# A change to a kernel

A Trainium2 kernel in raw Bass. Each change is traced through the code before it is run; then its result is given, and at the end why.

## The inputs

From the reference program:

~~~python
kernel_name = 'mk_flamingo_gated_d1_seqx_r4_957b65'
~~~

The reference program's inputs, by name, type and shape:

~~~text
x: float32 [4, 512, 512]
ctx_2048: float32 [4, 1601, 512]
g_xattn: float32 [1]
g_ffn: float32 [1]
L0_xattn_q_w: float32 [512, 512]
L0_xattn_q_b: float32 [512]
L0_xattn_k_w: float32 [512, 512]
L0_xattn_k_b: float32 [512]
L0_xattn_v_w: float32 [512, 512]
L0_xattn_v_b: float32 [512]
L0_xattn_k_img_w: float32 [512, 512]
L0_xattn_k_img_b: float32 [512]
L0_xattn_v_img_w: float32 [512, 512]
L0_xattn_v_img_b: float32 [512]
L0_xattn_o_w: float32 [512, 512]
L0_xattn_o_b: float32 [512]
L0_xattn_norm_q_w: float32 [512]
L0_xattn_norm_k_w: float32 [512]
L0_xattn_norm_k_img_w: float32 [512]
L0_ffn_w_gate: float32 [512, 8]
L0_ffn_w_gate_up: float32 [8, 512, 512]
L0_ffn_w_down: float32 [8, 256, 512]
L0_ffn_w_sh_gate_up: float32 [512, 2048]
L0_ffn_w_sh_down: float32 [1024, 512]
~~~

## The kernel

This version passes the check below. Parts that the changes do not touch are left out, as marked.

~~~python
import numpy as np
from contextlib import ExitStack
import concourse.bass as bass
from concourse import mybir
F32 = mybir.dt.float32
F32R = mybir.dt.float32r
U32 = mybir.dt.uint32
ACT = mybir.ActivationFunctionType
ALU = mybir.AluOpType
AX = mybir.AxisListType
NB = 4
D = 512
LQ = 512
NTXT, NIMG = 1344, 257
NK = NTXT + NIMG
NKP = NK + 1
NKT = 13
SCALE = 1.0 / float(np.sqrt(np.float32(32.0)))
NE = 8
class Queue:
    def __init__(self, eng, sem):
        self.eng, self.sem, self.n, self.seen = eng, sem, 0, {}
    def wait(self, *handles):
        for h in handles:
            if h is not None and self.seen.get(h[0].name, 0) < h[1]:
                self.eng.wait_ge(*h)
                self.seen[h[0].name] = h[1]
    def do(self, fn, *waits, mark=True):
        self.wait(*waits)
        ins = fn(self.eng)
        if mark:
            ins.then_inc(self.sem, 1)
            self.n += 1
            return (self.sem, self.n)
        return None
    def dma(self, slot, fn, *waits):
        self.wait(*waits)
        fn(self.eng).then_inc(slot.sem, 16)
        slot.n += 16
        return (slot.sem, slot.n)
class Slot:
    def __init__(self, sem):
        self.sem, self.n = sem, 0
class Banks:
    def __init__(self, banks):
        self.banks, self.at, self.readers = banks, 0, [[] for _ in banks]
    def take(self):
        i = self.at % len(self.banks)
        self.at += 1
        r, self.readers[i] = self.readers[i], []
        return self.banks[i], i, r
    def read_by(self, i, handle):
        self.readers[i].append(handle)
def flamingo_program(nc, ap):
    ctx = ExitStack()
    with ctx:
        def sem(name):
            return ctx.enter_context(nc.semaphore(name))
        PE, DVE, ACTQ, POOL, SP = (Queue(e, sem(n)) for e, n in (
            (nc.tensor, "c_pe"), (nc.vector, "c_dve"), (nc.scalar, "c_act"), (nc.gpsimd, "c_pool"), (nc.sync, "c_sp")))
        slots = []
        def slot(name):
            slots.append(Slot(sem(name)))
            return slots[-1]
        def sb(stack, name, shape, dt):
            return stack.enter_context(nc.sbuf_tensor(name, shape, dt))
        ps = ctx.enter_context(nc.psum_tensor("ps", [128, 8, 512], F32))
        KHd = nc.dram_tensor("KHd", (NB, D, NKP), F32).ap()
        KLd = nc.dram_tensor("KLd", (NB, D, NKP), F32).ap()
        Vd = nc.dram_tensor("Vd", (NB, NK, D), F32).ap()
        QHd = nc.dram_tensor("QHd", (NB, D, LQ), F32).ap()
        QLd = nc.dram_tensor("QLd", (NB, D, LQ), F32).ap()
        def barrier():
            h = [(q.sem, q.n) for q in (PE, DVE, ACTQ, POOL) if q.n] + [(s.sem, s.n) for s in slots if s.n]
            for q in (PE, DVE, ACTQ, POOL, SP):
                q.wait(*h)
        def three(out, ah, al, bh, bl, first, last, *waits):
            PE.do(lambda e: e.matmul(out, ah, bh, start=first, stop=False), *waits, mark=False)
            PE.do(lambda e: e.matmul(out, ah, bl, start=False, stop=False), mark=False)
            return PE.do(lambda e: e.matmul(out, al, bh, start=False, stop=last), mark=last)
        ident = sb(ctx, "ident", [128, 128], F32)
        acc = sb(ctx, "acc", [128, 16, D], F32)
        tg = sb(ctx, "tg", [128, 2], F32)
        gin = sb(ctx, "gin", [128, 2], F32)
        st3 = sb(ctx, "st3", [128, 16, 12], F32)
        h_st3 = {}
# ... lines 87 to 92 left out
        Kst = [sb(ctx, "Kst0", [128, 4, NKP], F32R)]
        Qst = [sb(ctx, "Qst0", [128, 4, LQ], F32R)]
        kflat = Kst[0][:].rearrange("p a b -> p (a b)")
        def in_kst0(at, k, n):
            return kflat[:, at:at + k * n].rearrange("p (k n) -> p k n", k=k)
# ... lines 98 to 103 left out
        QB, QNW, KB, KNW, VB, KIB, KINW, VIB = range(8)
        Whs = sb(p1, "Whs", [128, 4, 4, D], F32R)
        Wls = sb(p1, "Wls", [128, 4, 4, D], F32R)
        WQ, WK, WV, WKI, WVI = range(5)
# ... lines 108 to 113 left out
        kf = sb(p1, "kf", [128, 4, D], F32)
        lnst = sb(p1, "lnst", [128, 16, 4], F32)
        vf = sb(p1, "vf", [128, 2, D], F32)
        junk = sb(p1, "junk", [128, D], F32)
        sth = sb(p1, "sth", [128, 2, 4, 258], F32R)
        stl = sb(p1, "stl", [128, 2, 4, 258], F32R)
        xn = sb(p1, "xn", [128, 2, D], F32)
        st = sb(p1, "st", [128, 8, 8], F32)
        bst = sb(p1, "bst", [128, 4, 6], F32)
        s_ob = slot("s_ob")
        s_b, s_x, s_x0, s_w = slot("s_b"), slot("s_x"), slot("s_x0"), slot("s_w")
        s_raw = [slot(f"s_raw{i}") for i in range(2)]
        s_st = [slot(f"s_st{i}") for i in range(2)]
        s_v = [slot(f"s_v{i}") for i in range(2)]
        xv = ap["x"].rearrange("b (t p) d -> p (b t) d", p=128)
        h_x = [SP.dma(s_x0, lambda e: e.dma_start(acc[:, 0:4, :], xv[:, 0:4, :]))]
        wsplit, wfree = {}, None
        def fetch_w(name):
            return SP.dma(s_w, lambda e: e.dma_start(wraw, ap[name].rearrange("(k p) o -> p k o", p=128)), wfree)
        def split_w(w, h):
            nonlocal wfree
            hh = ACTQ.do(lambda e: e.activation(Wh[w], wraw, ACT.Copy), h)
            wfree = DVE.do(lambda e: e.tensor_sub(Wl[w], wraw, Wh[w].bitcast(F32)), h, hh)
            wsplit[w] = (hh, wfree)
        split_w(WQ, fetch_w("q_wT"))
        names = ["q_b", "norm_q_w", "k_b", "norm_k_w", "v_b", "k_img_b", "norm_k_img_w", "v_img_b"]
        for i, n in enumerate(names):
            h_bias = SP.dma(s_b, lambda e: e.dma_start(bias[:, i, :], ap[n].partition_broadcast(128)))
        h_x += [SP.dma(s_x, lambda e: e.dma_start(acc[:, 4:16, :], xv[:, 4:16, :]))] * 3
        later_w = [(WK, "k_wT"), (WV, "v_wT"), (WKI, "k_img_wT"), (WVI, "v_img_wT")]
        ra = Banks([0, 1])
        mm, tr = Banks(range(2, 6)), Banks(range(6, 8))
        nst = 0
        st_last = [None] * 8
        def rms_root(src, rows, row_wait):
            nonlocal nst
            r = nst % 8
            nst += 1
            a = ACTQ.do(lambda e: e.activation(junk[:rows], src, ACT.Square, accum_out=st[:rows, r, 0:1]),
                        row_wait, st_last[r], (ACTQ.sem, ACTQ.n))
            b_ = DVE.do(lambda e: e.tensor_scalar(st[:rows, r, 1:2], st[:rows, r, 0:1], 1.0 / D, 1e-6, ALU.mult, ALU.add), a)
            return r, ACTQ.do(lambda e: e.activation(st[:rows, r, 2:3], st[:rows, r, 1:2], ACT.Sqrt), b_)
        def rms_scale(src, rows, root, parts):
            r, c = root
            d = DVE.do(lambda e: e.reciprocal(st[:rows, r, 3:4], st[:rows, r, 2:3]), c)
            for p0, p1_, nw in parts:
                h = DVE.do(lambda e: e.scalar_tensor_tensor(src[p0:p1_], src[p0:p1_], st[p0:p1_, r, 3:4], bias[p0:p1_, nw, :], ALU.mult, ALU.mult), d)
            st_last[r] = h
            return h
        kf_free, vf_free = [None] * 4, [None] * 2
        st_free = [[] for _ in range(2)]
        nkf = nvf = 0
        def transposed(src, rows, src_wait, hi, lo, dst_waits, extra=False):
            bank, i, free = tr.take()
            for g in range(4):
                h = PE.do(lambda e, g=g: e.transpose(ps[:, bank, g * 128:g * 128 + rows], src[:, g * 128:g * 128 + 128], ident[:rows, :rows]),
                          src_wait, h_id, *free, mark=(g == 3))
            v = ps[:, bank, :].rearrange("p (g s) -> p g s", g=4)[:, :, 0:rows]
            a = ACTQ.do(lambda e: e.activation(hi, v, ACT.Copy), h, *dst_waits)
            d = DVE.do(lambda e: e.tensor_sub(lo, v, hi.bitcast(F32)), a, *dst_waits)
            tr.read_by(i, a)
            tr.read_by(i, d)
            return a, d, h
        xn_free = [None] * 2
# ... lines 178 to 180 left out
        def finish_q(b, t, slot3, hnorm):
            s, c0 = (t // 2) % 2, 128 * (t % 2)
            a, d, ht = transposed(kf[:, slot3, :], 128, hnorm, sth[:, s, :, c0:c0 + 128], stl[:, s, :, c0:c0 + 128], st_free[s])
            kf_free[slot3] = ht
            q_done.extend([a, d])
            if t % 2:
                for src, dst in ((sth, QHd), (stl, QLd)):
                    st_free[s] = [SP.dma(s_st[s], lambda e, src=src, dst=dst: e.dma_start(
                        dst[b].rearrange("(k p) s -> p k s", p=128)[:, :, 256 * s:256 * s + 256], src[:, s, :, 0:256].bitcast(F32)), *q_done)]
                q_done.clear()
        h_ln = {}
        def ln_stats(b):
            for k in range(4 * b, 4 * b + 4):
                a = DVE.do(lambda e: e.bn_stats(bst[:, k % 4, :], acc[:, k, :]), h_x[b])
            for k in range(4 * b, 4 * b + 4):
                a = DVE.do(lambda e: e.bn_aggr(lnst[:, k, 0:2], bst[:, k % 4, :]), a)
            v = lnst[:, 4 * b:4 * b + 4, :]
            a = DVE.do(lambda e: e.tensor_scalar(v[:, :, 2], v[:, :, 1], 1e-5, None, ALU.add), a)
            c = ACTQ.do(lambda e: e.activation(v[:, :, 3], v[:, :, 2], ACT.Sqrt), a)
            h_ln[b] = DVE.do(lambda e: e.reciprocal(v[:, :, 2], v[:, :, 3]), c)
        h_xn, h_xT, roots, scaled, h_q1 = {}, {}, {}, {}, {}
        KF = {}
# ... lines 203 to 244 left out
        NG = 4 * NB
        kst_free = [[] for _ in range(2)]
        qst_free = [[] for _ in range(2)]
        vg_free = [[] for _ in range(2)]
        h_k, h_q, h_v = {}, {}, {}
        def load_group(G, *waits):
            b, g, s = G // 4, G % 4, G % 2
            rows = slice(128 * g, 128 * g + 128)
            def head_rows(d):
                return d[b, rows, :].rearrange("(j p) s -> p j s", p=32)
            def load_k(jp):
                for p0, d in ((0, KHd), (32, KHd), (64, KLd)):
                    h_k[G, jp] = SP.dma(s_k2[s][jp], lambda e: e.dma_start(
                        Kst[s][p0:p0 + 32, 2 * jp:2 * jp + 2, :].bitcast(F32), head_rows(d)[:, 2 * jp:2 * jp + 2, :]), *kst_free[s], *waits)
            load_k(0)
            for p0, d in ((0, QHd), (32, QLd), (64, QHd)):
                h_q[G] = SP.dma(s_q2[s], lambda e: e.dma_start(Qst[s][p0:p0 + 32].bitcast(F32), head_rows(d)), *qst_free[s], *waits)
            load_k(1)
        def load_values(G):
            b, g, s = G // 4, G % 4, G % 2
            rows = slice(128 * g, 128 * g + 128)
            SP.dma(s_v2[s], lambda e: e.dma_start(
                Vg[s][:, 0:12, :], Vd[b, 0:1536, rows].rearrange("(t p) d -> p t d", p=128)), *vg_free[s])
            h_v[G] = SP.dma(s_v2[s], lambda e: e.dma_start(Vg[s][0:65, 12, :], Vd[b, 1536:NK, rows]))
        CH = [(0, 512), (512, 1024), (1024, NTXT), (NTXT, NKP)]
        mdone = {}
        def max_units(G):
            s = G % 2
            last = {}
            units = []
            for j in range(4):
                for qt in range(4):
                    for c, (c0, c1) in enumerate(CH):
                        def unit(qt=qt, j=j, c=c, c0=c0, c1=c1):
                            bank, i, free = ra.take()
                            h = PE.do(lambda e: e.matmul(ps[:, bank, 0:c1 - c0], Qst[s][0:96, j, 128 * qt:128 * qt + 128],
                                                         Kst[s][0:96, j, c0:c1], start=True, stop=True), h_k[G, j // 2], h_q[G], *free)
                            h = DVE.do(lambda e: e.reduce_max(mp[:, 4 * qt + j, c:c + 1], ps[:, bank, 0:c1 - c0], AX.X), h, last.get("mpfree"))
                            ra.read_by(i, h)
                            last["h"] = h
                            last["pe"] = (PE.sem, PE.n)
                        units.append(unit)
            hs = []
            def negated():
                a = DVE.do(lambda e: e.tensor_reduce(mx[:, :, 0], mp[:, :, 0:3], axis=AX.X, op=ALU.max), last["h"], mdone.get(("mn", G - 1)))
                b_ = DVE.do(lambda e: e.tensor_copy(mx[:, :, 1], mp[:, :, 3]), last["h"])
                for k in range(2):
                    c = DVE.do(lambda e, k=k: e.tensor_scalar(mn[:, :, 2 * k], mx[:, :, k], -1.0, None, ALU.mult), a, b_)
                    hs.append(DVE.do(lambda e, k=k: e.scalar_tensor_tensor(mn[:, :, 2 * k + 1], mx[:, :, k], -1.0, mn[:, :, 2 * k].bitcast(F32), ALU.mult, ALU.subtract), c))
            def rows_of_m():
                bank, i, free = ra.take()
                for qt in range(4):
                    h = PE.do(lambda e, qt=qt: e.transpose(ps[0:16, bank, 128 * qt:128 * qt + 128],
                                                           mn[:, 4 * qt:4 * qt + 4, :].bitcast(F32), ident[:]), *hs, *free, mark=(qt == 3))
                mdone[("mn", G)] = h
                h = DVE.do(lambda e: e.tensor_copy(mrow[:], ps[0:16, bank, :]), h, mdone.get(("row", G - 1)))
                ra.read_by(i, h)
                for j in range(4):
                    mdone[G] = SP.dma(s_m2[s], lambda e, j=j: e.dma_start(Qst[s][96:100, j, :].bitcast(F32), mrow[4 * j:4 * j + 4, :].bitcast(F32)), h, *qst_free[s])
                mdone[("row", G)] = mdone[G]
            return units, negated, rows_of_m
# ... lines 306 to 308 left out
        nchunk = 0
        def finish_k(b, c, j, rows, s, s3, hnorm, last, width):
            c0 = 128 * j
            a, d, ht = transposed(kf[:rows, s3, :], rows, hnorm, sth[:, s, :, c0:c0 + rows], stl[:, s, :, c0:c0 + rows], st_free[s])
            kf_free[s3] = ht
            k_done.extend([a, d])
            if c == 6:
                for q, dst in ((ACTQ, sth), (DVE, stl)):
                    if q is ACTQ:
                        k_done.append(q.do(lambda e, dst=dst: e.activation(dst[:, s, :, rows:rows + 1], dst[:, s, :, rows - 1:rows].bitcast(F32), ACT.Copy), a))
                    else:
                        k_done.append(q.do(lambda e, dst=dst: e.tensor_copy(dst[:, s, :, rows:rows + 1], dst[:, s, :, rows - 1:rows].bitcast(F32)), d))
            if last:
                for src, dst in ((sth, KHd), (stl, KLd)):
                    st_free[s] = [SP.dma(s_st[s], lambda e, src=src, dst=dst: e.dma_start(
                        dst[b].rearrange("(k p) s -> p k s", p=128)[:, :, 256 * c:256 * c + width],
                        src[:, s, :, 0:width].bitcast(F32)), *k_done)]
                k_done.clear()
        k_done = []
        units0, rows0_due = [], False
        chunks = [(b, c) for b in range(NB) for c in range(7)]
        h_raw, h_split = {}, {}
        def load_chunk(n):
            (b, c), s = chunks[n], n % 2
            w = 256 if c < 6 else 65
            h_raw[n] = SP.dma(s_raw[s], lambda e: e.dma_start(
                raw[:, s, :, 0:w], ctf[b].rearrange("(k p) s -> p k s", p=128)[:, :, 256 * c:256 * c + w]), *raw_free[s])
        def split_chunk(n):
            (b, c), s = chunks[n], n % 2
            w = 256 if c < 6 else 65
            hh = ACTQ.do(lambda e: e.activation(ch[:, s, :, 0:w], raw[:, s, :, 0:w], ACT.Copy), h_raw[n], ch_free[s])
            hl = POOL.do(lambda e: e.tensor_tensor(cl[:, s, :, 0:w], raw[:, s, :, 0:w], ch[:, s, :, 0:w].bitcast(F32), ALU.subtract), h_raw[n], hh, ch_free[s])
            raw_free[s] = [hh, hl]
            h_split[n] = (hh, hl)
        h_xb = []
        obb = bias[:, QB, :]
        h_ob = SP.dma(s_ob, lambda e: e.dma_start(obb, ap["o_b"].partition_broadcast(128)), scaled[15])
        load_chunk(0)
        load_chunk(1)
# ... lines 348 to 418 left out
        P = [sb(p2, f"P{i}", [128, 4, LQ], F32) for i in range(4)]
        sacc = sb(p2, "sacc", [128, 4, LQ], F32)
        aTh = sb(p2, "aTh", [128, 4, LQ], F32R)
        aTl = sb(p2, "aTl", [128, 4, LQ], F32R)
        Woh = sb(p2, "Woh", [128, 4, D], F32R)
        Wol = sb(p2, "Wol", [128, 4, D], F32R)
        woraw = P[1]
        rt = sb(p2, "rt", [128, D], F32)
        ot = sb(p2, "ot", [128, D], F32)
        oi = sb(p2, "oi", [128, D], F32)
        rr = sb(p2, "rr", [128, D], F32)
        pp = sb(p2, "pp", [128, D], F32)
        ones = sb(p2, "ones", [128, 32], F32)
        load_values(0)
        indf = P[0][96:100].rearrange("p a b -> p (a b)")[:, 0:NKP]
        SP.dma(s_c2, lambda e: e.dma_start(indf, ap["ind"]))
        h_wo = SP.dma(s_c2, lambda e: e.dma_start(woraw[:], ap["o_wT"].rearrange("(k p) o -> p k o", p=128)))
        h_ind = h_wo
        load_group(1)
        load_values(1)
        h_ones = DVE.do(lambda e: e.memset(ones[:], 1.0))
        hi_ = []
        for s in range(2):
            for j in range(4):
                hi_.append(ACTQ.do(lambda e, s=s, j=j: e.activation(Kst[s][96:100, j, :], indf, ACT.Copy), h_ind))
        h_indk = hi_[-1]
        a = ACTQ.do(lambda e: e.activation(Woh[:], woraw[:], ACT.Copy), h_wo)
        h_wos = DVE.do(lambda e: e.tensor_sub(Wol[:], woraw[:], Woh[:].bitcast(F32)), a)
        rb = Banks([2, 3, 4])
        ra.banks.append(5)
        ra.readers.append([])
        p_free = [[h_indk], [h_wos], [], []]
        npt = 0
        o_free = []
        a_free = []
        sacc_free, ot_free = None, None
        ON_POOL = (0, 1, 2, 4, 5, 7, 8)
        due = []
        def project(b, h6):
            for t in range(4):
                bank, i, free = ra.take()
                for kk in range(4):
                    h = three(ps[:, bank, :], aTh[:, kk, 128 * t:128 * t + 128], aTl[:, kk, 128 * t:128 * t + 128],
                              Woh[:, kk, :], Wol[:, kk, :], kk == 0, kk == 3, *h6, h_wos, *free)
                k = 4 * b + t
                d = DVE.do(lambda e: e.scalar_tensor_tensor(acc[:, k, :], ps[:, bank, :], tg[:, 0:1], acc[:, k, :], ALU.mult, ALU.add), h, h_xb[k])
                ra.read_by(i, d)
                d = DVE.do(lambda e: e.bn_stats(st3[:, k, 0:6], acc[:, k, :]), d)
                h_st3[k] = DVE.do(lambda e: e.bn_aggr(st3[:, k, 6:8], st3[:, k, 0:6]), d)
            a_free[:] = [h]
        h6 = []
        norm_due = []
        def normalised():
            Gd, hd = norm_due.pop()
            gd = Gd % 4
            he = ACTQ.do(lambda e: e.activation(aTh[:, gd, :], oi[:], ACT.Copy), hd, *a_free)
            hf = POOL.do(lambda e: e.tensor_tensor(aTl[:, gd, :], oi[:], aTh[:, gd, :].bitcast(F32), ALU.subtract), he, *a_free)
            h6[:] = [he, hf]
            if gd == 3:
                due.append((Gd // 4, [he, hf]))
        for G in range(NG):
            b, g, s = G // 4, G % 4, G % 2
            units = []
            if G + 1 < NG:
                units, negated, rows = max_units(G + 1)
            pslot, hexp, p_used = {}, {}, {}
            nu = 0
            h_sacc = None
            def unit(n):
                nonlocal nu
                for _ in range(n):
                    if nu < len(units):
                        units[nu]()
                        nu += 1
            def scores(kt, j):
                m = 128 if kt < 12 else 65
                pt = P[pslot[kt]]
                bank, i, free = rb.take()
                h = PE.do(lambda e: e.matmul(ps[:m, bank, :], Kst[s][0:100, j, 128 * kt:128 * kt + m], Qst[s][0:100, j, :],
                                             start=True, stop=True), h_k[G, j // 2], h_q[G], h_indk, mdone[G], *free)
                if kt == 12 and j == 3:
                    kst_free[s] = qst_free[s] = [h]
                h = ACTQ.do(lambda e: e.activation(pt[:m, j, :], ps[:m, bank, :], ACT.Exp, scale=SCALE), h, *p_free[pslot[kt]])
                rb.read_by(i, h)
                hexp[kt].append(h)
            def heads(bank, w, pt, p0, p1_, first, last, *waits):
                for j in range(4):
                    h = PE.do(lambda e: e.matmul(ps[32 * j:32 * j + 32, bank, :], w(j), pt[p0:p1_, j, :], start=first, stop=last,
                                                 tile_position=(p0, 32 * j)), *waits, *(o_free if first else []), mark=(j == 3))
                return h
            def weigh(kt, p0, p1_, first, last):
                h = heads(6, lambda j: Vg[s][p0:p1_, kt, 32 * j:32 * j + 32], P[pslot[kt]], p0, p1_, first, last, h_v[G], *hexp[kt])
                p_used[kt] = h
                p_free[pslot[kt]] = [h]
                return h
            def total(kt, p0, p1_, first, last):
                h = heads(7, lambda j: ones[p0:p1_, :], P[pslot[kt]], p0, p1_, first, last, h_ones, *hexp[kt])
                p_free[pslot[kt]] = [h]
                return h
            def add_on_pool(kt):
                nonlocal h_sacc
                i = ON_POOL.index(kt)
                if i == 0:
                    return
                x = P[pslot[ON_POOL[0]]] if i == 1 else sacc
                w = hexp[ON_POOL[0]] if i == 1 else [h_sacc]
                h_sacc = POOL.do(lambda e: e.tensor_tensor(sacc[:], x[:], P[pslot[kt]][:], ALU.add), *w, *hexp[kt], sacc_free)
                if i == 1:
                    p_free[pslot[ON_POOL[0]]].append(h_sacc)
                p_free[pslot[kt]].append(h_sacc)
            for kt in range(NKT):
                pslot[kt] = npt % 4
                npt += 1
                hexp[kt] = []
                n = 1 if kt >= 2 else 0
                for j in range(4):
                    scores(kt, j)
                    unit(n)
                if kt == 3 and norm_due:
                    normalised()
                if kt == 5 and due:
                    project(*due.pop())
                if 1 <= kt <= 10:
                    p = kt - 1
                    weigh(p, 0, 128, p == 0, False)
                    unit(n)
                    if p in ON_POOL:
                        add_on_pool(p)
                        unit(n if kt % 2 else 0)
                    else:
                        total(p, 0, 128, p == 3, False)
                        unit(2 * n)
                elif kt == 11:
                    weigh(10, 0, 64, False, True)
                    unit(2)
                    total(10, 0, 64, False, False)
                    unit(2)
                    h = heads(7, lambda j: ones[:, :], sacc, 0, 128, False, True, h_sacc)
                    sacc_free = h
                    h1 = ACTQ.do(lambda e: e.activation(ot[:], ps[:, 6, :], ACT.Copy), h, ot_free)
                    h2 = ACTQ.do(lambda e: e.activation(rt[:], ps[:, 7, :], ACT.Copy), h, ot_free)
                    o_free = [h1, h2]
                    if units:
                        unit(64)
                        negated()
                elif kt == 12:
                    weigh(10, 64, 128, True, False)
                    if units:
                        rows()
                    total(10, 64, 128, True, False)
                    weigh(11, 0, 128, False, False)
                    total(11, 0, 128, False, False)
            weigh(12, 0, 65, False, True)
            h = total(12, 0, 65, False, True)
            vg_free[s] = [h]
            h1 = DVE.do(lambda e: e.tensor_tensor(oi[:], ps[:, 6, :], rt[:], ALU.mult), h, h2, *h6)
            h3 = DVE.do(lambda e: e.tensor_tensor(ot[:], ot[:], ps[:, 7, :], ALU.mult), h, h2)
            h4 = DVE.do(lambda e: e.tensor_tensor(pp[:], rt[:], ps[:, 7, :], ALU.mult), h, h2)
            o_free = [h1, h3, h4]
            ot_free = h4
            h5 = DVE.do(lambda e: e.reciprocal(rr[:], pp[:]), h4)
            hc = POOL.do(lambda e: e.tensor_tensor(oi[:], oi[:], ot[:], ALU.add), h1, h3)
            hd = POOL.do(lambda e: e.tensor_tensor(oi[:], oi[:], rr[:], ALU.mult), hc, h5)
            ot_free = hd
            norm_due.append((G, hd))
            if G + 2 < NG:
                load_group(G + 2)
                load_values(G + 2)
        normalised()
        project(*due.pop())
        p2.close()
        barrier()
        p3 = ExitStack()
        xTh = sb(p3, "xTh", [128, 4, 2048], F32R)
        xTl = sb(p3, "xTl", [128, 4, 2048], F32R)
        gur = [sb(p3, f"gur{i}", [128, 4, 512], F32) for i in range(1)]
        dnr = [sb(p3, f"dnr{i}", [128, 2, 512], F32) for i in range(1)]
        guh = [in_kst0(0, 4, 512), sb(p3, "guh1", [128, 4, 512], F32R)]
        gul = [in_kst0(2048, 4, 512), sb(p3, "gul1", [128, 4, 512], F32R)]
        dnh = [in_kst0(4096, 2, 512), sb(p3, "dnh1", [128, 2, 512], F32R)]
        dnl = [in_kst0(5120, 2, 512), sb(p3, "dnl1", [128, 2, 512], F32R)]
        ah = [Qst[0][:, 0:2, :], Qst[0][:, 2:4, :]]
        al = [sb(p3, f"al{i}", [128, 2, 512], F32R) for i in range(2)]
        sg = sb(p3, "sg", [128, 2, 512], F32)
        af = sb(p3, "af", [128, 2, 512], F32)
        xn3 = sb(p3, "xn3", [128, 2, D], F32)
        gtr = sb(p3, "gtr", [128, 4, NE], F32)
        gth = sb(p3, "gth", [128, 4, NE], F32R)
        gtl = sb(p3, "gtl", [128, 4, NE], F32R)
        iot = sb(p3, "iot", [128, NE], F32)
        cmb = sb(p3, "cmb", [128, 16, NE], F32)
        lg = sb(p3, "lg", [128, 16, NE], F32)
        lm = sb(p3, "lm", [128, 16, NE], F32)
        li = sb(p3, "li", [128, 16, NE], U32)
        wt = sb(p3, "wt", [128, 16, 8], F32)
        s_c3, s_gu, s_out = slot("s_c3"), slot("s_gu"), slot("s_out")
        SP.dma(s_c3, lambda e: e.dma_start(iot[:], ap["iota8"]))
        h_gt = SP.dma(s_c3, lambda e: e.dma_start(gtr[:], ap["w_gate"].rearrange("(k p) n -> p k n", p=128)))
        a = ACTQ.do(lambda e: e.activation(gth[:], gtr[:], ACT.Copy), h_gt)
        h_gts = DVE.do(lambda e: e.tensor_sub(gtl[:], gtr[:], gth[:].bitcast(F32)), a)
        NX = 12
        raw3_free = []
        wx_free = [[], []]
        h_wx = {}
        def load_expert(x):
            nonlocal raw3_free
            s = ORDER.index(x) % 2
            if x < NE:
                h = SP.dma(s_gu, lambda e: e.dma_start(gur[0][:], ap["w_gate_up"][x].rearrange("(k p) f -> p k f", p=128)), *raw3_free)
                h = SP.dma(s_gu, lambda e: e.dma_start(dnr[0][:], ap["w_down"][x].rearrange("(k p) h -> p k h", p=128)))
            else:
# ... lines 630 to 641 left out
        ORDER = [8, 9, 10, 11] + list(range(NE))
# ... lines 643 to 647 left out
        h_xt, xn3_free, h_xn3 = [], [None] * 2, {}
        def normed(k):
            xs = k % 2
            h_xn3[k] = DVE.do(lambda e: e.tensor_scalar(xn3[:, xs, :], acc[:, k, :], st3[:, k, 6:7], st3[:, k, 10:11], ALU.subtract, ALU.mult), h_rs, xn3_free[xs])
        normed(0)
        for k in range(16):
            xs = k % 2
            bank, i, free = tr3.take()
            for g in range(4):
                h = PE.do(lambda e: e.transpose(ps[:, bank, 128 * g:128 * g + 128], xn3[:, xs, 128 * g:128 * g + 128], ident[:]), h_xn3[k], *free, mark=(g == 3))
            xn3_free[xs] = h
            if k + 1 < 16:
                normed(k + 1)
            v = ps[:, bank, :].rearrange("p (g s) -> p g s", g=4)
            hi, lo = xTh[:, :, 128 * k:128 * k + 128], xTl[:, :, 128 * k:128 * k + 128]
            a = ACTQ.do(lambda e: e.activation(hi, v, ACT.Copy), h)
            d = DVE.do(lambda e: e.tensor_sub(lo, v, hi.bitcast(F32)), a)
            tr3.read_by(i, a)
            tr3.read_by(i, d)
            h_xt.append((a, d))
        h_lg = []
        def route(k):
            for kk in range(4):
                h = three(ps[:, 7, NE * k:NE * k + NE], xTh[:, kk, 128 * k:128 * k + 128], xTl[:, kk, 128 * k:128 * k + 128],
                          gth[:, kk, :], gtl[:, kk, :], kk == 0, kk == 3, *h_xt[k], h_gts)
            h_lg.append(h)
        def combine_weights():
            a = DVE.do(lambda e: e.tensor_copy(lg[:].rearrange("p k n -> p (k n)"), ps[:, 7, 0:16 * NE]), h_lg[-1])
            for k in range(16):
                m = DVE.do(lambda e: e.max(lm[:, k, :], lg[:, k, :]), a)
            for k in range(16):
                m = DVE.do(lambda e: e.max_index(li[:, k, :], lm[:, k, :], lg[:, k, :]), m)
            a = DVE.do(lambda e: e.tensor_sub(wt[:, :, 0], lm[:, :, 1], lm[:, :, 0]), m)
            c = ACTQ.do(lambda e: e.activation(wt[:, :, 1], wt[:, :, 0], ACT.Exp), a)
            a = DVE.do(lambda e: e.tensor_scalar(wt[:, :, 2], wt[:, :, 1], 1.0, None, ALU.add), c)
            a = DVE.do(lambda e: e.reciprocal(wt[:, :, 3], wt[:, :, 2]), a)
            a = DVE.do(lambda e: e.tensor_scalar(wt[:, :, 4], wt[:, :, 3], tg[:, 1:2], None, ALU.mult), a)
            a = DVE.do(lambda e: e.tensor_tensor(wt[:, :, 5], wt[:, :, 4], wt[:, :, 1], ALU.mult), a)
            a = DVE.do(lambda e: e.tensor_copy(wt[:, :, 6:8], li[:, :, 0:2]), a)
            for k in range(16):
                d = DVE.do(lambda e: e.tensor_scalar(lg[:, k, :], iot[:], wt[:, k, 7:8], wt[:, k, 5:6], ALU.is_equal, ALU.mult), a, h_gt)
                d = DVE.do(lambda e: e.tensor_scalar(cmb[:, k, :], iot[:], wt[:, k, 6:7], wt[:, k, 4:5], ALU.is_equal, ALU.mult), a)
            return DVE.do(lambda e: e.tensor_tensor(cmb[:], cmb[:], lg[:], ALU.add), d)
        h_cmb = None
        up3, dn3 = Banks([0, 1, 2, 3]), Banks([4, 5, 6])
# ... lines 693 to 698 left out
        nstep = 0
        def down(n, tb, s, hact):
            x, w = ORDER[n], n % 2
            for t in range(4):
                bank, i, free = dn3.take()
                k = 4 * tb + t
                for kk in range(2):
                    h = three(ps[:, bank, :], ah[s][:, kk, 128 * t:128 * t + 128], al[s][:, kk, 128 * t:128 * t + 128],
                              dnh[w][:, kk, :], dnl[w][:, kk, :], kk == 0, kk == 1, *hact, *h_wx[x], *free)
                sc = cmb[:, k, x:x + 1] if x < NE else tg[:, 1:2]
                d = DVE.do(lambda e: e.scalar_tensor_tensor(acc[:, k, :], ps[:, bank, :], sc, acc[:, k, :], ALU.mult, ALU.add), h, acc_last[k], h_xn3[k], h_cmb)
                dn3.read_by(i, d)
                acc_last[k] = d
            a_free3[s] = [h]
            if tb == 3:
                wx_free[w] = [h]
                if n + 2 < NX:
                    load_expert(ORDER[n + 2])
            if n == NX - 1:
                for t in range(4):
                    k = 4 * tb + t
                    SP.dma(s_out, lambda e, k=k: e.dma_start(ap["out"].rearrange("b (t p) d -> p (b t) d", p=128)[:, k, :], acc[:, k, :]), acc_last[k])
        load_expert(ORDER[1])
        for n, x in enumerate(ORDER):
            w = n % 2
            for tb in range(4):
# ... lines 725 to 727 left out
                for f in range(2):
                    got = []
                    for half in range(2):
                        bank, i, free = up3.take()
                        c0 = 256 * half + 128 * f
                        for kk in range(4):
                            h = three(ps[:, bank, :], guh[w][:, kk, c0:c0 + 128], gul[w][:, kk, c0:c0 + 128],
                                      xTh[:, kk, 512 * tb:512 * tb + 512], xTl[:, kk, 512 * tb:512 * tb + 512], kk == 0, kk == 3,
                                      *h_wx[x], *h_xt[4 * tb + 3], *free)
                        got.append((bank, i, h))
                    (bg, ig, hg), (bu, iu, hu) = got
                    a = ACTQ.do(lambda e, f=f, bg=bg: e.activation(sg[:, f, :], ps[:, bg, :], ACT.Silu), hg, sg_free[f])
                    up3.read_by(ig, a)
                    d = DVE.do(lambda e, f=f, bu=bu: e.tensor_tensor(af[:, f, :], sg[:, f, :], ps[:, bu, :], ALU.mult), a, hu, *af_free[f])
                    up3.read_by(iu, d)
                    sg_free[f] = d
                    c = ACTQ.do(lambda e, f=f, s=s: e.activation(ah[s][:, f, :], af[:, f, :], ACT.Copy), d, *a_free3[s])
                    g_ = DVE.do(lambda e, f=f, s=s: e.tensor_sub(al[s][:, f, :], af[:, f, :], ah[s][:, f, :].bitcast(F32)), c, *a_free3[s])
                    af_free[f] = [g_]
                    hact += [c, g_]
                if pend:
                    down(*pend)
                if n == 0:
                    for k in range(4 * tb, 4 * tb + 4):
                        route(k)
                    if tb == 3:
                        h_cmb = combine_weights()
                pend = (n, tb, s, hact)
        down(*pend)
        SP.wait((s_out.sem, s_out.n))
        for s in slots:
            SP.wait((s.sem, s.n))
        p3.close()
def kernel(**inputs):
    import concourse.bacc as _bacc
    from concourse.bass_utils import run_bass_kernel_spmd as _run
    def X(n):
        return np.asarray(inputs[n])
    c = X("ctx_2048")
    ctxT = np.ascontiguousarray(np.concatenate([c[:, NIMG:], c[:, :NIMG]], axis=1).transpose(0, 2, 1))
    ind = np.zeros((4, NKP), np.float32)
    ind[0:2, :NTXT] = 1.0
    ind[2:4, NTXT:] = 1.0
    arrays = {
        "x": X("x"), "ctxT": ctxT, "g_xattn": X("g_xattn"), "g_ffn": X("g_ffn"),
# ... lines 773 to 783 left out
    for name, a in arrays.items():
        a = np.ascontiguousarray(a)
        ins["in_" + name] = a
        ap[name] = nc.dram_tensor("in_" + name, a.shape, mybir.dt.from_np(a.dtype), kind="ExternalInput").ap()
    ap["out"] = nc.dram_tensor("out_0", (NB, LQ, D), F32, kind="ExternalOutput").ap()
# ... lines 789 to 792 left out
~~~

## The check

Each version is built for the chip and then run in the instruction-level simulator with its race detector on. The run must end, and the outputs must be finite and agree with the reference within bounds. A version can fail by a data race, a semaphore race, a deadlock, NaN or inf, wrong values, a read of memory that it has not written, or a refusal by the build. The simulator fills memory that was never written with NaN and refuses most reads of bytes that still belong to an earlier tile.

## Change 1, to the kernel above

~~~diff
--- before.py
+++ after.py
@@ -325,6 +325,13 @@
                         src[:, s, :, 0:width].bitcast(F32)), *k_done)]
                 k_done.clear()
         k_done = []
+        h_indk, hx = [], scaled[15]
+        xflat = xn[96:100].rearrange("p a b -> p (a b)")
+        for c0, c1 in ((0, NKP // 2), (NKP // 2, NKP)):
+            h = SP.dma(s_ob, lambda e: e.dma_start(xflat[:, 0:c1 - c0], ap["ind"][:, c0:c1]), hx, *xn_free)
+            for j in range(4):
+                hx = ACTQ.do(lambda e: e.activation(Kst[0][96:100, j, c0:c1], xflat[:, 0:c1 - c0], ACT.Copy), h, *wsplit[WQ], hq)
+        h_indk.append(hx)
         units0, rows0_due = [], False
         chunks = [(b, c) for b in range(NB) for c in range(7)]
         h_raw, h_split = {}, {}
@@ -437,65 +444,43 @@
         load_group(1)
         load_values(1)
         h_ones = DVE.do(lambda e: e.memset(ones[:], 1.0))
-        hi_ = []
-        for s in range(2):
-            for j in range(4):
-                hi_.append(ACTQ.do(lambda e, s=s, j=j: e.activation(Kst[s][96:100, j, :], indf, ACT.Copy), h_ind))
-        h_indk = hi_[-1]
+        for j in range(4):
+            h = ACTQ.do(lambda e: e.activation(Kst[1][96:100, j, :], indf, ACT.Copy), h_ind)
+        h_indk.append(h)
         a = ACTQ.do(lambda e: e.activation(Woh[:], woraw[:], ACT.Copy), h_wo)
         h_wos = DVE.do(lambda e: e.tensor_sub(Wol[:], woraw[:], Woh[:].bitcast(F32)), a)
         rb = Banks([2, 3, 4])
         ra.banks.append(5)
         ra.readers.append([])
-        p_free = [[h_indk], [h_wos], [], []]
+        p_free = [[h_indk[1]], [h_wos], [], []]
         npt = 0
         o_free = []
         a_free = []
-        sacc_free, ot_free = None, None
         ON_POOL = (0, 1, 2, 4, 5, 7, 8)
-        due = []
-        def project(b, h6):
-            for t in range(4):
-                bank, i, free = ra.take()
-                for kk in range(4):
-                    h = three(ps[:, bank, :], aTh[:, kk, 128 * t:128 * t + 128], aTl[:, kk, 128 * t:128 * t + 128],
-                              Woh[:, kk, :], Wol[:, kk, :], kk == 0, kk == 3, *h6, h_wos, *free)
-                k = 4 * b + t
-                d = DVE.do(lambda e: e.scalar_tensor_tensor(acc[:, k, :], ps[:, bank, :], tg[:, 0:1], acc[:, k, :], ALU.mult, ALU.add), h, h_xb[k])
-                ra.read_by(i, d)
-                d = DVE.do(lambda e: e.bn_stats(st3[:, k, 0:6], acc[:, k, :]), d)
-                h_st3[k] = DVE.do(lambda e: e.bn_aggr(st3[:, k, 6:8], st3[:, k, 0:6]), d)
-            a_free[:] = [h]
-        h6 = []
-        norm_due = []
-        def normalised():
-            Gd, hd = norm_due.pop()
-            gd = Gd % 4
-            he = ACTQ.do(lambda e: e.activation(aTh[:, gd, :], oi[:], ACT.Copy), hd, *a_free)
-            hf = POOL.do(lambda e: e.tensor_tensor(aTl[:, gd, :], oi[:], aTh[:, gd, :].bitcast(F32), ALU.subtract), he, *a_free)
-            h6[:] = [he, hf]
-            if gd == 3:
-                due.append((Gd // 4, [he, hf]))
-        for G in range(NG):
-            b, g, s = G // 4, G % 4, G % 2
-            units = []
-            if G + 1 < NG:
-                units, negated, rows = max_units(G + 1)
-            pslot, hexp, p_used = {}, {}, {}
-            nu = 0
-            h_sacc = None
-            def unit(n):
-                nonlocal nu
-                for _ in range(n):
-                    if nu < len(units):
-                        units[nu]()
-                        nu += 1
+        shared = {"sacc": None, "ot": None, "o": [], "a": []}
+        def project_tile(b, t, h6):
+            k = 4 * b + t
+            bank, i, free = ra.take()
+            for kk in range(4):
+                h = three(ps[:, bank, :], aTh[:, kk, 128 * t:128 * t + 128], aTl[:, kk, 128 * t:128 * t + 128],
+                          Woh[:, kk, :], Wol[:, kk, :], kk == 0, kk == 3, *h6, h_wos, *free)
+            d = DVE.do(lambda e: e.scalar_tensor_tensor(acc[:, k, :], ps[:, bank, :], tg[:, 0:1], acc[:, k, :], ALU.mult, ALU.add), h, h_xb[k])
+            ra.read_by(i, d)
+            d = DVE.do(lambda e: e.bn_stats(st3[:, k, 0:6], acc[:, k, :]), d)
+            h_st3[k] = DVE.do(lambda e: e.bn_aggr(st3[:, k, 6:8], st3[:, k, 0:6]), d)
+            shared["a"] = [h]
+        def group(G):
+            g, s = G % 4, G % 2
+            pslot, hexp, at_end = {}, {}, {}
+            h_sacc = [None]
             def scores(kt, j):
                 m = 128 if kt < 12 else 65
+                if j == 0:
+                    pslot[kt], hexp[kt] = (NKT * G + kt) % 4, []
                 pt = P[pslot[kt]]
                 bank, i, free = rb.take()
                 h = PE.do(lambda e: e.matmul(ps[:m, bank, :], Kst[s][0:100, j, 128 * kt:128 * kt + m], Qst[s][0:100, j, :],
-                                             start=True, stop=True), h_k[G, j // 2], h_q[G], h_indk, mdone[G], *free)
+                                             start=True, stop=True), h_k[G, j // 2], h_q[G], h_indk[s], mdone[G], *free)
                 if kt == 12 and j == 3:
                     kst_free[s] = qst_free[s] = [h]
                 h = ACTQ.do(lambda e: e.activation(pt[:m, j, :], ps[:m, bank, :], ACT.Exp, scale=SCALE), h, *p_free[pslot[kt]])
@@ -504,88 +489,127 @@
             def heads(bank, w, pt, p0, p1_, first, last, *waits):
                 for j in range(4):
                     h = PE.do(lambda e: e.matmul(ps[32 * j:32 * j + 32, bank, :], w(j), pt[p0:p1_, j, :], start=first, stop=last,
-                                                 tile_position=(p0, 32 * j)), *waits, *(o_free if first else []), mark=(j == 3))
+                                                 tile_position=(p0, 32 * j)), *waits, *(shared["o"] if first else []), mark=(j == 3))
                 return h
             def weigh(kt, p0, p1_, first, last):
                 h = heads(6, lambda j: Vg[s][p0:p1_, kt, 32 * j:32 * j + 32], P[pslot[kt]], p0, p1_, first, last, h_v[G], *hexp[kt])
-                p_used[kt] = h
-                p_free[pslot[kt]] = [h]
+                p_free[pslot[kt]] = p_free_pool.pop((G, kt), []) + [h]
                 return h
             def total(kt, p0, p1_, first, last):
                 h = heads(7, lambda j: ones[p0:p1_, :], P[pslot[kt]], p0, p1_, first, last, h_ones, *hexp[kt])
                 p_free[pslot[kt]] = [h]
                 return h
             def add_on_pool(kt):
-                nonlocal h_sacc
                 i = ON_POOL.index(kt)
                 if i == 0:
                     return
                 x = P[pslot[ON_POOL[0]]] if i == 1 else sacc
-                w = hexp[ON_POOL[0]] if i == 1 else [h_sacc]
-                h_sacc = POOL.do(lambda e: e.tensor_tensor(sacc[:], x[:], P[pslot[kt]][:], ALU.add), *w, *hexp[kt], sacc_free)
+                w = hexp[ON_POOL[0]] if i == 1 else [h_sacc[0]]
+                h = h_sacc[0] = POOL.do(lambda e: e.tensor_tensor(sacc[:], x[:], P[pslot[kt]][:], ALU.add), *w, *hexp[kt], shared["sacc"])
+                p_free_pool[G, kt] = [h]
                 if i == 1:
-                    p_free[pslot[ON_POOL[0]]].append(h_sacc)
-                p_free[pslot[kt]].append(h_sacc)
-            for kt in range(NKT):
-                pslot[kt] = npt % 4
-                npt += 1
-                hexp[kt] = []
-                n = 1 if kt >= 2 else 0
+                    p_free_pool[G, ON_POOL[0]] = [h]
+            def pool_total():
+                h = heads(7, lambda j: ones[:, :], sacc, 0, 128, False, True, h_sacc[0])
+                shared["sacc"] = h
+                h1 = ACTQ.do(lambda e: e.activation(ot[:], ps[:, 6, :], ACT.Copy), h, shared["ot"])
+                h2 = ACTQ.do(lambda e: e.activation(rt[:], ps[:, 7, :], ACT.Copy), h, shared["ot"])
+                shared["o"] = [h1, h2]
+                at_end["txt"] = h2
+            def end(h):
+                h2 = at_end["txt"]
+                h1 = DVE.do(lambda e: e.tensor_tensor(oi[:], ps[:, 6, :], rt[:], ALU.mult), h, h2, *shared.get("h6", []))
+                h3 = DVE.do(lambda e: e.tensor_tensor(ot[:], ot[:], ps[:, 7, :], ALU.mult), h, h2)
+                h4 = DVE.do(lambda e: e.tensor_tensor(pp[:], rt[:], ps[:, 7, :], ALU.mult), h, h2)
+                shared["o"] = [h1, h3, h4]
+                hr, out = [], []
+                def inverse(c):
+                    cs = slice(128 * c, 128 * c + 128)
+                    hr.append(DVE.do(lambda e: e.reciprocal(rr[:, cs], pp[:, cs]), h4))
+                def normalise():
+                    hc = POOL.do(lambda e: e.tensor_tensor(oi[:], oi[:], ot[:], ALU.add), h1, h3)
+                    hd = POOL.do(lambda e: e.tensor_tensor(oi[:], oi[:], rr[:], ALU.mult), hc, hr[-1])
+                    shared["ot"] = hd
+                    out.append(hd)
+                def split():
+                    he = ACTQ.do(lambda e: e.activation(aTh[:, g, :], oi[:], ACT.Copy), out[0], *shared["a"])
+                    hf = POOL.do(lambda e: e.tensor_tensor(aTl[:, g, :], oi[:], aTh[:, g, :].bitcast(F32), ALU.subtract), he, *shared["a"])
+                    shared["h6"] = [he, hf]
+                later[2] += [lambda: inverse(0)]
+                later[3] += [lambda: inverse(1)]
+                later[4] += [lambda: inverse(2)]
+                later[5] += [lambda: inverse(3), normalise]
+                later[7] += [split]
+                if g == 3:
+                    for t in range(4):
+                        later[8 + t // 2] += [lambda t=t: project_tile(G // 4, t, shared["h6"])]
+            return scores, weigh, total, add_on_pool, pool_total, end
+        later = [[] for _ in range(NKT)]
+        p_free_pool = {}
+        units = []
+        for step in range(NKT * NG + 2):
+            G, kt = divmod(step, NKT)
+            unit_n = 0
+            def unit(n):
+                for _ in range(n):
+                    if units:
+                        units.pop(0)()
+                        if not units:
+                            negated()
+            if kt == 0 and G < NG:
+                cur = group(G)
+                if G + 1 < NG:
+                    units, negated, rows = max_units(G + 1)
+            n = 1 if kt >= 2 else 0
+            if G < NG:
+                scores = cur[0]
                 for j in range(4):
+                    if kt == 11 and j == 0:
+                        pass
                     scores(kt, j)
                     unit(n)
-                if kt == 3 and norm_due:
-                    normalised()
-                if kt == 5 and due:
-                    project(*due.pop())
-                if 1 <= kt <= 10:
-                    p = kt - 1
-                    weigh(p, 0, 128, p == 0, False)
+                if kt - 1 in ON_POOL:
+                    cur[3](kt - 1)
+                while later[kt]:
+                    later[kt].pop(0)()
+            if step >= 2:
+                pG, pk = divmod(step - 2, NKT)
+                if pk == 0:
+                    past = cur
+                _, weigh, total, add_on_pool, pool_total, end = past
+                if pk < 10:
+                    weigh(pk, 0, 128, pk == 0, False)
                     unit(n)
-                    if p in ON_POOL:
-                        add_on_pool(p)
-                        unit(n if kt % 2 else 0)
-                    else:
-                        total(p, 0, 128, p == 3, False)
-                        unit(2 * n)
-                elif kt == 11:
-                    weigh(10, 0, 64, False, True)
-                    unit(2)
-                    total(10, 0, 64, False, False)
-                    unit(2)
-                    h = heads(7, lambda j: ones[:, :], sacc, 0, 128, False, True, h_sacc)
-                    sacc_free = h
-                    h1 = ACTQ.do(lambda e: e.activation(ot[:], ps[:, 6, :], ACT.Copy), h, ot_free)
-                    h2 = ACTQ.do(lambda e: e.activation(rt[:], ps[:, 7, :], ACT.Copy), h, ot_free)
-                    o_free = [h1, h2]
-                    if units:
+                    if pk not in ON_POOL:
+                        total(pk, 0, 128, pk == 3, False)
+                        unit(n)
+                    unit(n if kt % 2 else 0)
+                    if pk == 9:
+                        weigh(10, 0, 64, False, True)
+                        unit(2)
+                        total(10, 0, 64, False, False)
                         unit(64)
-                        negated()
-                elif kt == 12:
+                        pool_total()
+                elif pk == 10:
                     weigh(10, 64, 128, True, False)
-                    if units:
+                    if pG + 1 < NG:
                         rows()
                     total(10, 64, 128, True, False)
+                elif pk == 11:
                     weigh(11, 0, 128, False, False)
                     total(11, 0, 128, False, False)
-            weigh(12, 0, 65, False, True)
-            h = total(12, 0, 65, False, True)
-            vg_free[s] = [h]
-            h1 = DVE.do(lambda e: e.tensor_tensor(oi[:], ps[:, 6, :], rt[:], ALU.mult), h, h2, *h6)
-            h3 = DVE.do(lambda e: e.tensor_tensor(ot[:], ot[:], ps[:, 7, :], ALU.mult), h, h2)
-            h4 = DVE.do(lambda e: e.tensor_tensor(pp[:], rt[:], ps[:, 7, :], ALU.mult), h, h2)
-            o_free = [h1, h3, h4]
-            ot_free = h4
-            h5 = DVE.do(lambda e: e.reciprocal(rr[:], pp[:]), h4)
-            hc = POOL.do(lambda e: e.tensor_tensor(oi[:], oi[:], ot[:], ALU.add), h1, h3)
-            hd = POOL.do(lambda e: e.tensor_tensor(oi[:], oi[:], rr[:], ALU.mult), hc, h5)
-            ot_free = hd
-            norm_due.append((G, hd))
-            if G + 2 < NG:
+                else:
+                    weigh(12, 0, 65, False, True)
+                    h = total(12, 0, 65, False, True)
+                    vg_free[pG % 2] = [h]
+                    end(h)
+                    if pG + 2 < NG:
+                        load_values(pG + 2)
+            if kt == 12 and G + 2 < NG:
                 load_group(G + 2)
-                load_values(G + 2)
-        normalised()
-        project(*due.pop())
+        for x in later:
+            while x:
+                x.pop(0)()
         p2.close()
         barrier()
         p3 = ExitStack()
@@ -606,6 +630,7 @@
         gth = sb(p3, "gth", [128, 4, NE], F32R)
         gtl = sb(p3, "gtl", [128, 4, NE], F32R)
         iot = sb(p3, "iot", [128, NE], F32)
+        lrow = sb(p3, "lrow", [NE, 4, 512], F32)
         cmb = sb(p3, "cmb", [128, 16, NE], F32)
         lg = sb(p3, "lg", [128, 16, NE], F32)
         lm = sb(p3, "lm", [128, 16, NE], F32)
@@ -666,11 +691,18 @@
             tr3.read_by(i, d)
             h_xt.append((a, d))
         h_lg = []
-        def route(k):
+        def route(tb):
+            bank, i, free = up3.take()
             for kk in range(4):
-                h = three(ps[:, 7, NE * k:NE * k + NE], xTh[:, kk, 128 * k:128 * k + 128], xTl[:, kk, 128 * k:128 * k + 128],
-                          gth[:, kk, :], gtl[:, kk, :], kk == 0, kk == 3, *h_xt[k], h_gts)
-            h_lg.append(h)
+                h = three(ps[0:NE, bank, :], gth[:, kk, :], gtl[:, kk, :], xTh[:, kk, 512 * tb:512 * tb + 512], xTl[:, kk, 512 * tb:512 * tb + 512],
+                          kk == 0, kk == 3, *h_xt[4 * tb + 3], h_gts, *free)
+            d = DVE.do(lambda e: e.tensor_copy(lrow[:, tb, :], ps[0:NE, bank, :]), h)
+            up3.read_by(i, d)
+            return d
+        def logits_across(tb, d):
+            for t in range(4):
+                k = 4 * tb + t
+                h_lg.append(PE.do(lambda e: e.transpose(ps[:, 7, NE * k:NE * k + NE], lrow[:, tb, 128 * t:128 * t + 128], ident[0:NE, 0:NE]), d))
         def combine_weights():
             a = DVE.do(lambda e: e.tensor_copy(lg[:].rearrange("p k n -> p (k n)"), ps[:, 7, 0:16 * NE]), h_lg[-1])
             for k in range(16):
@@ -748,10 +780,13 @@
                 if pend:
                     down(*pend)
                 if n == 0:
-                    for k in range(4 * tb, 4 * tb + 4):
-                        route(k)
-                    if tb == 3:
-                        h_cmb = combine_weights()
+                    d = route(tb)
+                    if tb:
+                        logits_across(tb - 1, d_route)
+                    d_route = d
+                if n == 1 and tb == 0:
+                    logits_across(3, d_route)
+                    h_cmb = combine_weights()
                 pend = (n, tb, s, hact)
         down(*pend)
         SP.wait((s_out.sem, s_out.n))
~~~

### Trace

1. The diff, hunk by hunk.
- Phase-1 hunk: two SP DMAs on slot `s_ob` bring halves of `ap["ind"]` into `xn[96:100]`; eight ACT copies fill `Kst[0][96:100]`; `h_indk` becomes a list.
- Phase-2 setup: ACT fills only `Kst[1][96:100]`, and `p_free[0]` takes `h_indk[1]`. State moves into `shared`.
- Group body: `weigh`/`total` lag `scores` by two steps; Pool additions lag by one. The end work goes into `later[2..9]`. This touches banks 6, 7, `rb`, `ra`, `P`, `sacc`, `ot`, `rt`, `oi`, `rr`, `pp`, `aTh`, `aTl`.
- Phase 3: new `lrow [8,4,512]`; `route(tb)` writes an `up3` bank; `logits_across` transposes into bank 7; `combine_weights` moves to n == 1, tb == 0.

2. Shapes in the first hunk. `NKP` is 1602, so the halves are (0, 801) and (801, 1602). `xflat` is `xn[96:100]` flattened to 1024 columns, and 801 fit. The ACT copies start at partition 96, cover 4 partitions and write F32R from F32, as the removed copies did. Who writes the bytes first? The DMA writes `xflat` and ACT waits on its handle `h`. The shapes close.

3. Reuse of `xn`. The first DMA waits `scaled[15]` and `*xn_free`. The second waits `hx`, the last of the four ACT copies of the first half, so it cannot overwrite the staging bytes while ACT reads them. The variable `hq`, the aliases inside Kst0 and the later users of `xn` are partly left out (kernel); nothing is concluded about them.

4. Counts on `s_ob`. The slot is created by `s_ob = slot("s_ob")`, and the only other printed user is `h_ob = SP.dma(s_ob, lambda e: e.dma_start(obb, ...), scaled[15])`. By hand, taking the count as 0 before:
- trip 0: the DMA's handle is (s_ob, 16). ACT waits >= 16 and runs four copies; hx is the fourth.
- trip 1: SP waits hx, then issues; the handle is (s_ob, 32). ACT waits >= 32 before its fifth copy.
- then `h_ob`: the handle is (s_ob, 48).
Can trip 1 disturb the wait for 16? SP issues it after hx, which comes after that wait. This pair is ordered.

5. Does anything order the third DMA after ACT's wait for 32? Between the second `ind` DMA and `h_ob` the code holds the second half's four ACT copies, `h_indk.append(hx)`, definitions, list assignments and `h_xb = []`, `obb = bias[:, QB, :]`. None emits an SP instruction. The only wait of `h_ob` is `scaled[15]`, already taken by SP as the initial `hx`, so `self.seen` drops it. SP therefore issues the `o_b` DMA directly behind the second half, and both are in flight on one semaphore.

6. Can the 32 be reached by other increments? After trip 0 the value is 16. The second half adds 16 and `o_b` adds 16, in pieces. The Trainium skill's "DMA: Bandwidth & Descriptors" says that with HWDGE a DMA using k engines gets 16 - k at once and the rest as each engine lands, that completion is not FIFO per issuing engine, and that two DMAs sharing one semaphore can satisfy a wait before the first has landed. The `ind` half has four partitions, so by the page's rule its data can ride as few as four engines: 12 arrive immediately, making 28. Four increments from `o_b` then make 32 while the `ind` bytes are still in flight. ACT's `Kst[0][96:100, j, 801:1602]` copies could then read `xflat` too early. The wait for 32 can thus be met by different increments. This is a semaphore race, and no line on SP separates the two DMAs.

7. How do the other shared slots behave? On `s_c2` the line `h_ind = h_wo` takes the total of both loads. `load_k` keeps the handle of its third DMA; `s_b` keeps the eighth. In each, nobody waits for an intermediate total. Only the new `s_ob` wait does so with a later DMA outstanding. `h_ob` itself waits 48, the total, and is sound.

8. P slots in phase 2. At step 2, `cur[3](1)` issues the first Pool add and records `p_free_pool[G,0]` and `[G,1]`; `weigh(0)` follows in the same step and pops the first. `scores(4)` reuses that slot at step 4 with [Pool handle, PE handle]. In the middle, tile 9 is off Pool: `total(9)` comes last on PE, so its handle covers the weigh. Tile 12 is weighed at the next group's kt = 1, and its slot is next needed at kt = 3. The slots close.

9. Switch of groups. `past = cur` happens at kt = 2, and pk 11 and 12 still use the old closures at kt 0 and 1. The 64 units are drained by `unit(64)` at pk 9, where the emptying pop calls `negated()`; `rows()` follows at kt = 12, before `scores` of G+1 reads `mdone[G+1]`. The last group has step 208 and 209 for pk 11 and 12. These order properly.

10. Deferred end work. Could the next group's `rr` or `rt` be overwritten early? `normalise` sets `shared["ot"] = hd` at kt = 5, and `pool_total` waits it at kt = 11; `h4` waits `h2`, which followed hd, and `inverse` waits `h4`. `oi` is rewritten only after `shared["h6"]`. `aTh` waits `shared["a"]`, set by `project_tile` at kt 8 and 9. Closed.

11. Router. `ps[0:8, bank, :]` is 512 fp32, one bank. `lrow` is written by DVE before each transpose waits on its handle. Four transposes per tb fill 16 × 8 = 128 columns of bank 7, outside `dn3` and `up3`. `combine_weights` waits `h_lg[-1]`, the last of 16 in-order PE operations; `h_cmb` is set before the first `down` of n = 0, tb = 3? At n = 0, `down(*pend)` runs for tb = 0 to 2.

12. Correction to step 11: `down` for (0, 0) is called at tb = 1, with `h_cmb` still None. ORDER begins 8, 9, 10, 11, whose `sc` is `tg[:, 1:2]`, not `cmb`. Routed experts start at n = 4, long after `h_cmb` exists. Closed.

13. Weighing. The restructured groups and the router close on the printed waits. The fault met first is in phase 1: ACT's wait for 32 on `s_ob` with the `o_b` DMA able to supply part of the count. It follows from the instruction order alone, and precedes any stale data it may cause. The forecast is a semaphore race.

Verdict before the run: it fails with a semaphore race (chance of passing: 6 in 100).

### Result

The version failed with a semaphore race.

~~~text
SemaphoreRace: Activation (I-994) waits for semaphore $106 s_ob >= 32, which can be met by SP (I-992) (incremented it to 32) and also by SP (I-998) (incremented it to 48): on hardware the wait may pass after either.
~~~

## Trying a fix

Steps 5 and 6 found it: Activation I-994 is the wait for `s_ob` >= 32, SP I-992 the second `ind` half, and SP I-998 the `o_b` load. The load must follow the staged copies; `h_indk[0]` supplies that order without another semaphore. No other printed slot needs mending.

~~~diff
--- before.py
+++ after.py
@@ -350,5 +350,5 @@
         h_xb = []
         obb = bias[:, QB, :]
-        h_ob = SP.dma(s_ob, lambda e: e.dma_start(obb, ap["o_b"].partition_broadcast(128)), scaled[15])
+        h_ob = SP.dma(s_ob, lambda e: e.dma_start(obb, ap["o_b"].partition_broadcast(128)), scaled[15], h_indk[0])
         load_chunk(0)
         load_chunk(1)
~~~

SP now waits for the eighth ACT copy, itself behind the wait for 32, so the increment to 48 is ordered after that wait. The copies precede this point in ACT's order and need no later SP work, so no cycle is expected. No count or space changes. The left-out definition of `hq` and the aliases in `Kst0` could still hide a second fault, but the printed schedule closes. Chance of passing: 86 in 100.

The patched version passed the check.

The run confirms that ordering the `o_b` load behind the copies removes the reported race; the patched version was not run on a chip. The patch cures the fault and keeps the change. SP now gives up overlapping that load, and the `load_chunk` calls behind it, with the second half's staging. "The load must follow the staged copies" asks for more than the rule does: an order after ACT's wait for 32 is enough, and so is an SP wait for `s_ob` >= 32 before the load. The pass bears out "No other printed slot needs mending" for this check; the printed lines alone do not show it, since the later handles of `s_gu` lie in left-out lines of `load_expert`.

## Why change 1 failed

The deciding rule is in the message and in the Trainium skill's "DMA: Bandwidth & Descriptors": two DMAs in flight must not share a semaphore whose intermediate total is awaited. The earlier kernel had, in the printed lines, only the `o_b` DMA on `s_ob`, so its full count had one source. By that page a chip could copy stale staging bytes into the indicator rows; not run.

The trace in hindsight. The forecast of a semaphore race was right. Steps 4 to 6 decided it, and their totals and missing SP wait agree with the code and the message.

Step 7's "Only the new `s_ob` wait does so" reaches further than the printed lines, since the handles of `s_gu` end in the left-out part of `load_expert`; its named cases, `s_c2`, `s_b` and `load_k`, recount correctly. Step 3 rightly left `hq` and the Kst0 aliases open. Step 12 mends the doubt left in step 11: the first four entries of `ORDER` use `tg`, so `h_cmb` may be None there.

The patched version, which keeps the regrouped attention and the router, settles for this check what step 3 left open and bears out the conclusions of steps 8 to 12, though no run tested those hunks alone.

To carry over. When a change puts a new DMA on an existing semaphore, list every DMA on it in issue order, and for each wait on an intermediate total check that the next DMA goes out only after that wait has passed, or after the DMAs that it counts have landed; otherwise give the new DMA its own semaphore.
